# Two message-passing layers, then a batch-normalised feed-forward block over nodes

A Trainium2 kernel in raw Bass, and a series of changes to it. Each change is traced through the code, then its result is given.

Both message-passing layers run over groups of edges, Pool passing a group only when its messages are ready and counting it in `retired` when its scatter is done. A Gram pass over node chunks then gives the means and covariance from which the hidden layer's batch statistics are computed. The main pass walks chunks of up to 512 nodes: ScalarE's `prepare` and VectorE's `add_agg` build `h[0]`, which is turned, sent through `hT_table` into `hT_f` and split into high and low parts. TensorE forms the hidden layer from seven block products per pair of row blocks and accumulates the down projection, while Pool forms the block differences in `t_f` and picks norm factors into two `norm_now` slots. Explicit semaphores order all engines and DMAs, most counts naming a group, a chunk or a piece of one.

## The inputs

The reference program's inputs, by name, type and shape:

~~~text
x: float32 [50000, 256]
src: int32 [25000]
dst: int32 [25000]
edge_weight: float32 [25000]
L0_gnn_W: float32 [256, 256]
L1_gnn_W1: float32 [256, 1024]
L1_gnn_b1: float32 [1024]
L1_gnn_gamma: float32 [1024]
L1_gnn_beta: float32 [1024]
L1_gnn_W2: float32 [1024, 256]
L1_gnn_b2: float32 [256]
~~~

## The kernel

This version passes the check below. Parts that the changes do not touch are left out, as marked.

~~~python
def gnn_program(nc, x, src, dst, edge_weight, W, W1, b1, gamma, beta, W2, b2, out):
    from contextlib import ExitStack
    import concourse.bass as bass
    from concourse import mybir
    F32, F32R, I32 = mybir.dt.float32, mybir.dt.float32r, mybir.dt.int32
    ALU = mybir.AluOpType
    ACT = mybir.ActivationFunctionType
    P = 128
    N, D = x.shape
    E = src.shape[0]
    HID = W1.shape[1]
    KB = D // P
    MB = HID // P
    EPS = 1e-5
    QUAD = 4
    COLS = -(-E // (P * QUAD)) * QUAD
    GROUPS = COLS // QUAD
    FULL_EDGE_ROWS = E // COLS
    LAST_EDGES = E - FULL_EDGE_ROWS * COLS
    assert FULL_EDGE_ROWS == P - 1
    EVEN_ROWS = FULL_EDGE_ROWS // 16 * 16
    LOAD_PARTS = 16 * 3
    DUMP_ROWS = P * QUAD
    AHEAD = 4
    RING = (27, 8)
    LEAD = (29, 8)
    SPREAD = GROUPS - 4
    ROWS = 4
    CHUNK = P * ROWS
    FULL_CHUNKS = N // CHUNK
    TAIL_NODES = N - FULL_CHUNKS * CHUNK
    TAIL_ROWS = 3
    TAIL_P = TAIL_NODES // TAIL_ROWS
    assert TAIL_P * TAIL_ROWS == TAIL_NODES and TAIL_P <= P and TAIL_P % 16 == 0
    CHUNKS = FULL_CHUNKS + 1
    assert CHUNKS == 2 * GROUPS
    ZERO_PIECES = 40
    ZERO_LEN = N * D // ZERO_PIECES // P
    assert ZERO_PIECES * P * ZERO_LEN == N * D and ZERO_LEN >= DUMP_ROWS * D // P and ZERO_PIECES + AHEAD + 1 <= GROUPS
    COPY_PIECES = 10
    COPY_PARTS = 2500
    assert N * D % (COPY_PIECES * COPY_PARTS) == 0
    x1_table = nc.dram_tensor("x1_table", (N + DUMP_ROWS, D), F32, kind="Internal").ap()
    agg_table = nc.dram_tensor("agg_table", (N + DUMP_ROWS, D), F32, kind="Internal").ap()
    hT_table = nc.dram_tensor("hT_table", (2, D, CHUNK), F32, kind="Internal").ap()
    def full_chunks(table):
        return table[0:FULL_CHUNKS * CHUNK, :].rearrange("(c p j) d -> c p (j d)", p=P, j=ROWS)
    def tail_chunk(table):
        return table[FULL_CHUNKS * CHUNK:N, :].rearrange("(p j) d -> p (j d)", j=TAIL_ROWS)
    with ExitStack() as ctx:
        def sb(name, shape, dt=F32):
            return ctx.enter_context(nc.sbuf_tensor(name, shape, dt))
        def sem(name):
            return ctx.enter_context(nc.semaphore(name))
# ... lines 55 to 95 left out
        SLOT = QUAD * D
        LOADS = 4
        with ExitStack() as edge_stage:
            def edge_sb(name, shape, dt=F32):
                return edge_stage.enter_context(nc.sbuf_tensor(name, shape, dt))
# ... lines 101 to 104 left out
        BOTH_LAYERS = (RING[1] + 5) * SLOT + 2 * QUAD * QUAD * P + 2 * QUAD * P
        ring = [carve(edge_tiles, s * SLOT, QUAD, D)[0] for s in range(RING[1])]
        ring += [carve(edge_ring, s * SLOT, QUAD, D)[0] for s in range(RING[0] - RING[1])]
        EDGE_AT = RING[1] * SLOT
# ... lines 109 to 118 left out
        SQUARE = 32
        BANDS = P // SQUARE
        CB = D // SQUARE
        HALF = CHUNK // 2
        PAIRS = MB // 2
        A11, A12, A22, S1, S2, S3, S4 = range(7)
        B11, B22, B21, T1, T2, T3, T4 = range(7)
        WEIGHT_PARTS, H_PARTS = 7, 7
        HT_SIZE = H_PARTS * HALF
# ... lines 128 to 163 left out
        ps_a = ctx.enter_context(nc.psum_tensor("ps_a", [P, 4, 512], F32))
        ps_b = ctx.enter_context(nc.psum_tensor("ps_b", [P, 4, 512], F32))
# ... lines 166 to 259 left out
        class Turn:
            def __init__(self, i, per, base):
                self.i, self.per, self.base = i, per, base
            def __add__(self, d):
                return Turn(self.i, self.per, self.base + d)
            @property
            def n(self):
                return self.i * self.per + self.base if self.per else self.base
            def slot(self, slots):
                assert self.per % slots == 0
                return self.base % slots
            def use(self, slots):
                return self.i * (self.per // slots) + self.base // slots if self.per else self.base // slots
            def n_above(self, least):
                return self.per > 0 or self.base > least
            def below(self, end):
                return self.per > 0 or 0 <= self.base < end
        def turns(eng, total, head, tail, step, loop=None, per=AHEAD):
            for t in range(head):
                step(Turn(0, 0, t))
            passes = (total - head - tail) // per
            def body(i):
                for u in range(per):
                    step(Turn(i, per, head + u))
            if loop:
                loop(passes, body)
            else:
                with eng.Fori(0, passes) as i:
                    body(i)
            for t in range(head + passes * per, total):
                step(Turn(0, 0, t))
        assert LOADS == 4
        MAIN_PASSES = (CHUNKS - 1 - 3) // LOADS
        def shape_of(n):
            return (TAIL_P, TAIL_ROWS) if isinstance(n, int) and n == CHUNKS - 1 else (P, ROWS)
        def has(n, ahead):
            return not isinstance(n, int) or n + ahead < CHUNKS
        def is_first(n):
            return isinstance(n, int) and n == 0
        def following(n, s, k):
            return n + 1, (s + 1) % LOADS, (k if s < LOADS - 1 else k + 1)
        def width(n):
            return shape_of(n)[1] * P
        def turn_of(s, k):
            return 2 * k + s // 2
        def after_next(n, s, k):
            return following(*following(n, s, k))
        def third_next(n, s, k):
            return following(*after_next(n, s, k))
        def quarters(i):
            pair = ps_a[:, 2 * (i % 2):2 * (i % 2) + 2, :].rearrange("p t (v x) -> p (t v) x", v=2)
            return pair
# ... lines 312 to 324 left out
        def moved_rows(n):
            return 16 * (2 * TAIL_ROWS if isinstance(n, int) and n == CHUNKS - 1 else ROWS)
        def halves(j):
            return range(0, 2), range(2, j)
        def main_schedule(eng, step, loop=None):
            step(0, 0, 0)
            def body(i):
                for u in range(1, LOADS + 1):
                    step(LOADS * i + u, u % LOADS, i + u // LOADS)
            if loop:
                loop(MAIN_PASSES, body)
            else:
                with eng.Fori(0, MAIN_PASSES) as i:
                    body(i)
            for n in range(MAIN_PASSES * LOADS + 1, CHUNKS):
                step(n, n % LOADS, n // LOADS)
# ... lines 341 to 346 left out
        def chunk_of(table, c):
            if isinstance(c, int) and c == CHUNKS - 1:
                return tail_chunk(table)
            return full_chunks(table)[bass.ds(c, 1), :, :].rearrange("c p e -> p (c e)")
        def tile_of(tile, c):
            p, j = shape_of(c)
            return tile[0:p, 0:j, :].rearrange("p j d -> p (j d)")
        @block.sync
        def _(sp):
            sp.sem_inc(out_retired, 2)
            def pieces(table):
                return table[0:N, :].rearrange("n d -> (n d)").rearrange("(i a e) -> i a e", i=COPY_PIECES, a=COPY_PARTS)
            def copy_piece(i):
                if i >= 2:
                    sp.wait_ge(x1_copied[i % 2], 16 * (i // 2))
                sp.dma_start(pieces(x1_table)[i], pieces(x)[i]).then_inc(x1_copied[i % 2], 16)
# ... lines 363 to 371 left out
            def zero_piece(i):
                sp.wait_ge(layers[0].retired, i + AHEAD + 1)
                sp.dma_start(agg_pieces[bass.ds(i, 1), :, :].rearrange("i p e -> p (i e)"), zeros[:, :]).then_inc(agg_zeroed, 16)
            def load_w1():
                sp.dma_start(w1_f[:, :, :], W1.rearrange("(k p) n -> p k n", p=P)).then_inc(w12_loaded, 16)
            def load_w2():
                sp.dma_start(w2_f[:, :, :], W2.rearrange("(m p) n -> p m n", p=P)).then_inc(w12_loaded, 16)
# ... lines 379 to 389 left out
            def load_stats(c, s, k):
                sp.wait_ge(stats_taken, c + 1)
                sp.dma_start(tile_of(x1_in[s], c), chunk_of(x1_table, c)).then_inc(stats_loaded[s], 16)
            chunk_schedule(sp, load_stats)
            sp.wait_ge(stats_taken, CHUNKS + 2)
            def load_gram_x(t):
                s = t.slot(LOADS)
                sp.dma_start(tile_of(x1_in[s], t.n), chunk_of(x1_table, t.n)).then_inc(gram_x_loaded[s], 16)
            def load_gram_agg(t):
                s = t.slot(LOADS)
                sp.dma_start(tile_of(agg_in[s], t.n), chunk_of(agg_table, t.n)).then_inc(gram_a_loaded[s], 16)
            def load_gram(t):
                if t.n_above(LOADS - 1):
                    sp.wait_ge(gram_h, t.n + 1)
                    load_gram_x(t)
                load_gram_agg(t)
            for c in range(LOADS):
                load_gram_x(Turn(0, 0, c))
            sp.wait_ge(layers[1].retired, GROUPS + AHEAD)
            turns(sp, CHUNKS, LOADS, 4, load_gram)
            sp.wait_ge(gram_h, CHUNKS + LOADS)
            def load_main(n, s):
                sp.dma_start(tile_of(x1_in[s % 2], n), chunk_of(x1_table, n)).then_inc(main_loaded[s % 2], 16)
                sp.dma_start(tile_of(agg_in[s % 2], n), chunk_of(agg_table, n)).then_inc(main_loaded[s % 2], 16)
            def load_x1_out(n, s):
                for rows, parts, bands in band_rows(x1_table, n):
                    sp.dma_start(x1_out[s % 2][parts, bands, :], rows).then_inc(x1_out_loaded[s % 2], 16)
            def store_turned(n, s):
                columns = width(n) // BANDS
                sp.wait_ge(turned_ready, n + 1)
                by_band = hT_table[s % 2].rearrange("(c e) t -> e c t", e=SQUARE)
                for a in range(BANDS):
                    rows = h_turned[a * SQUARE:(a + 1) * SQUARE, :].rearrange("e (c t) -> e c t", c=CB)
                    sp.dma_start(by_band[:, :, a * columns:(a + 1) * columns], rows[:, :, 0:columns]).then_inc(hT_stored, 16)
            def load_hT(n, s):
                sp.wait_ge(hT_stored, 16 * BANDS * n + 16 * BANDS)
                sp.dma_start(hT_f[:, 0:KB * width(n)].rearrange("p (k t) -> p k t", k=KB),
                             hT_table[s % 2, :, 0:width(n)].rearrange("(k p) t -> p k t", p=P)).then_inc(hT_loaded, 16)
            def store(n, s, k):
                sp.wait_ge(out_ready, n + 1)
                for rows, parts, bands in band_rows(out, n):
                    sp.dma_start(rows, out_sb[s % 2][parts, bands, :]).then_inc(out_stored[s % 2], 16)
                if has(n, 3):
                    load_hT(n + 3, s + 3)
                if has(n, 2):
                    load_x1_out(n + 2, s)
                if has(n, 6):
                    sp.wait_ge(h_ready, n + 5)
                    load_main(n + 6, s + 6)
                if has(n, 4):
                    store_turned(n + 4, s)
                sp.wait_ge(out_stored[s % 2], 16 * ROWS * turn_of(s, k) + moved_rows(n))
                sp.sem_inc(out_retired, 1)
            load_main(0, 0)
            load_main(1, 1)
            store_turned(0, 0)
            load_hT(0, 0)
            load_x1_out(0, 0)
            load_x1_out(1, 1)
            for n in (2, 3):
                sp.wait_ge(h_ready, n - 1)
# ... lines 451 to 463 left out
            STORE_PASSES = (CHUNKS - 1 - 6 - 1) // LOADS
# ... lines 465 to 470 left out
        def _(pool):
# ... lines 472 to 498 left out
            def wait_message(l, t):
                pool.wait_ge(l.scatter_ready, t + 3)
                pool.wait_ge(l.message_ready, t + 3)
# ... lines 502 to 507 left out
            def gathers_before(l, t):
                return QUAD * l.lead + min(t, SPREAD) * QUAD * (GROUPS - l.lead) // SPREAD
            pool.wait_ge(ids_blank, 3)
            pool.wait_ge(dst_loaded, LOAD_PARTS)
            for l in layers:
# ... lines 513 to 516 left out
                if l.n == 0:
                    for s in range(2):
                        pool.wait_ge(x1_copied[s], 16 * COPY_PIECES // 2)
                    pool.wait_ge(dump_zeroed, 32)
                else:
                    pool.wait_ge(agg_zeroed, 16 * ZERO_PIECES)
                wait_message(l, 0)
# ... lines 524 to 526 left out
                    if t < GROUPS - 1:
                        for op in range(gathers_before(l, t), gathers_before(l, t + 1)):
                            gather(l, op)
                        wait_message(l, t + 1)
                    pool.wait_ge(l.scattered[t % 2], (t // 2 + 1) * (16 * QUAD))
                    pool.sem_inc(l.retired, 1)
            def mix_h(n, after=None):
                half = width(n) // 2
                b12, b11, b22, b21 = (hT_f[:, q * half:(q + 1) * half] for q in range(4))
                t1, t2, t3, t4 = (t_f[:, q * half:(q + 1) * half] for q in range(4))
                pool.wait_ge(hT_loaded, 16 * n + 16)
                if after is not None:
                    pool.wait_ge(hid_lo_ready, MB * after + 2)
                    if not is_first(after):
                        pool.wait_ge(down_half, after)
                if not is_first(n):
                    pool.wait_ge(hT_lo_ready, 2 * n)
                pool.tensor_tensor(t1, b12, b11, ALU.subtract).then_inc(t1_ready, 1)
                pool.tensor_tensor(t3, b22, b12, ALU.subtract)
                pool.wait_ge(t1_ready, n + 1)
                pool.tensor_tensor(t2, b22, t1, ALU.subtract).then_inc(t2_ready, 1)
                pool.wait_ge(t2_ready, n + 1)
                pool.tensor_tensor(t4, b21, t2, ALU.subtract).then_inc(t_ready, 1)
            def main(n, s, k):
                if has(n, 1):
                    mix_h(n + 1, after=n)
                if has(n, 4):
                    pick_norm(n + 4, s % 2)
            def pick_norm(c, s):
                pool.tensor_copy(norm_now[s][:, 0, :], node_rstd[:, bass.ds(c, 1), :].rearrange("p c j -> p (c j)"))
                pool.tensor_copy(norm_now[s][:, 1, :], node_shift[:, bass.ds(c, 1), :].rearrange("p c j -> p (c j)")).then_inc(norm_picked, 1)
            def gram_norm(t):
                s, (p, j) = t.slot(2), shape_of(t.n)
                r = j - 1
                pool.wait_ge(norm_picked, t.n + 1)
                pool.wait_ge(gram_x_loaded[t.slot(LOADS)], t.use(LOADS) * 16 + 16)
                pool.wait_ge(gram_h, t.n + LOADS - 1)
                pool.sem_inc(pool_gate, 1)
                pool.tensor_scalar(relu_ln[s][0:p, r, :], x1_in[t.slot(LOADS)][0:p, r, :], norm_now[s][0:p, 0, r:r + 1],
# ... lines 566 to 568 left out
            pool.wait_ge(norm_picked, CHUNKS + 2)
            pool.wait_ge(ln_ready, 1)
            pick_norm(2, 0)
            mix_h(0)
            pool.wait_ge(ln_ready, 2)
            pick_norm(3, 1)
            main_schedule(pool, main)
        @block.scalar
        def _(act):
            def load_edges(tile, ids, loaded):
                for p0, p1, cols in ((0, EVEN_ROWS, COLS), (EVEN_ROWS, FULL_EDGE_ROWS, COLS), (FULL_EDGE_ROWS, P, LAST_EDGES)):
                    act.dma_start(tile[p0:p1, 0:cols], ids[p0 * COLS:p0 * COLS + (p1 - p0) * cols].rearrange(
                        "(p c) -> p c", c=cols)).then_inc(loaded, 16)
# ... lines 582 to 590 left out
            act.wait_ge(wT_done, 1)
            act.activation(wT_hi[:, :, :].rearrange("p k o -> p (k o)"), ps_a[:, 0, 0:KB * D], ACT.Copy).then_inc(wT_ready, 1)
            for l in layers:
                act.sem_inc(l.message_ready, 2)
                act.sem_inc(l.targets_ready, 1)
            act.wait_ge(consts_ready, 2)
            def take_targets(l, t):
                s = t.slot(2)
                act.wait_ge(l.targets_spread, t.n + 1)
                act.wait_ge(l.same_ready, t.n + 1)
                act.activation(targets_sb[s], ps_a[:, 0, :], ACT.Copy).then_inc(l.targets_ready, 1)
            def std(l, t):
                s = t.slot(2)
# ... lines 604 to 622 left out
            def take_sums(l, t):
                for kb in range(KB):
                    act.wait_ge(l.summed, t.n * KB + kb + 1)
                    act.activation(summed_hi[:, kb, :], ps_a[:, 2 + kb, :], ACT.Copy).then_inc(l.sums_hi_ready, 1)
            def take_message(l, t):
                s = t.slot(2)
# ... lines 629 to 661 left out
            def gram_norm(t):
                s = t.slot(LOADS)
                act.wait_ge(norm_picked, t.n + 1)
                act.wait_ge(gram_x_loaded[s], t.use(LOADS) * 16 + 16)
                act.wait_ge(gram_h, t.n + LOADS - 1)
                relu_norm(t.n, t.slot(2), s).then_inc(gram_relu, 1)
            def gram(t):
                s = t.slot(2)
                if (t + 1).below(CHUNKS):
                    gram_norm(t + 1)
                act.wait_ge(gram_h, t.n + LOADS + 1)
                act.wait_ge(gram_used, t.n + 1)
                p, j = shape_of(t.n)
                act.activation(gram_in[s][0:p, 0:j, 0, :], h[s][0:p, 0:j, :], ACT.Copy).then_inc(gram_hi, 1)
            gram_norm(Turn(0, 0, 0))
            turns(act, CHUNKS, 0, 4, gram)
            def prepare(n, s, k, half):
                p, j = shape_of(n)
                if half == 0:
                    act.wait_ge(norm_picked, CHUNKS + n + 1)
                    act.wait_ge(main_loaded[s % 2], 32 * turn_of(s, k) + 32)
                    if not is_first(n):
                        act.wait_ge(h_ready, n)
                for r in halves(j)[half]:
                    ins = act.activation(relu_ln[0][0:p, r, :], x1_in[s % 2][0:p, r, :], ACT.Relu,
                                         scale=norm_now[s % 2][0:p, 0, r:r + 1], bias=norm_now[s % 2][0:p, 1, r:r + 1])
                if half == 1:
                    ins.then_inc(ln_ready, 1)
            prepare(0, 0, 0, 0)
            prepare(0, 0, 0, 1)
            act.wait_ge(gram_used, CHUNKS + 2)
            act.activation(gram0[:, :], ps_a[:, 0, :], ACT.Copy)
            act.activation(gram1[:, :], ps_a[:, 1, 0:D + P], ACT.Copy).then_inc(bn_act, 1)
            def take_hT(n, s):
                half = width(n) // 2
                act.wait_ge(hT_loaded, 16 * n + 16)
                act.activation(hT_hi[s % 2][:, 0:T1 * half], hT_f[:, half:4 * half], ACT.Copy).then_inc(hT_hi_ready, 1)
            def take_mixed(n, s):
                half = width(n) // 2
                act.wait_ge(t_ready, n + 1)
                act.activation(hT_hi[s % 2][:, T1 * half:H_PARTS * half], t_f[:, 0:4 * half], ACT.Copy).then_inc(hT_hi_ready, 1)
            prepare(1, 1, 0, 0)
            prepare(1, 1, 0, 1)
            take_hT(0, 0)
            take_mixed(0, 0)
            act.wait_ge(bn_pe, 4)
            act.activation(bn_std[:, :], ps_b[:, 1, 0:MB], ACT.Sqrt, bias=eps_col[:, :]).then_inc(bn_act, 1)
            def relu_hidden(n, m):
                w = width(n)
                i, lower = m // 2, m % 2
                act.wait_ge(up_done, MB * n + m + 1)
                if not lower:
                    act.wait_ge(u3_read, PAIRS * n + i + 1)
                if m >= 2 or not is_first(n):
                    act.wait_ge(hid_lo_ready, MB * n + m - 1)
                from_ps = quarters(i)[:, 1:3, 0:w // 2] if lower else quarters(i)[:, 0:4:3, 0:w // 2]
                act.activation(hid[m % 2][:, 0:w].rearrange("p (v x) -> p v x", v=2), from_ps, ACT.Relu,
                               scale=bn_scale[:, m:m + 1], bias=bn_bias[:, m:m + 1]).then_inc(hid_ready, 1)
            def hidden_high(n, m):
                w = width(n)
                if m >= 4 or not is_first(n):
                    act.wait_ge(down_done, MB * n + m - 3)
                act.wait_ge(hid_ready, MB * n + m + 1)
                act.activation(hid_hi[m % 4][:, 0:w], hid[m % 2][:, 0:w], ACT.Copy).then_inc(hid_hi_ready, 1)
            def take_p1_p5(n, i):
                half = width(n) // 2
                act.wait_ge(p1_p5_done, PAIRS * n + i + 1)
                act.activation(quarters(i)[:, 2, 0:half], quarters(i)[:, 0, 0:half], ACT.Copy)
                act.activation(p5_sb[i % 2][:, 0:half], quarters(i)[:, 1, 0:half], ACT.Copy).then_inc(p1_p5_taken, 1)
            def main(n, s, k):
                first = is_first(n)
                if not first:
                    relu_hidden(n - 1, 6)
                take_p1_p5(n, 0)
                if first:
                    prepare(*after_next(n, s, k), 0)
                    prepare(*after_next(n, s, k), 1)
                if not first:
                    hidden_high(n - 1, 6)
                    relu_hidden(n - 1, 7)
                if not first and has(n, 3):
                    prepare(*third_next(n, s, k), 0)
                if not first:
                    hidden_high(n - 1, 7)
                if has(n, 1):
                    take_hT(n + 1, s + 1)
                take_p1_p5(n, 1)
                relu_hidden(n, 0)
                hidden_high(n, 0)
                relu_hidden(n, 1)
                hidden_high(n, 1)
                relu_hidden(n, 2)
                take_p1_p5(n, 2)
                hidden_high(n, 2)
                relu_hidden(n, 3)
                hidden_high(n, 3)
                take_p1_p5(n, 3)
                relu_hidden(n, 4)
                if has(n, 1):
                    take_mixed(n + 1, s + 1)
                if first:
                    prepare(*third_next(n, s, k), 0)
                if has(n, 3):
                    prepare(*third_next(n, s, k), 1)
                hidden_high(n, 4)
                relu_hidden(n, 5)
                hidden_high(n, 5)
# ... lines 769 to 774 left out
        def _(dve):
            class Chain:
                def __init__(self):
                    self.before, self.n = 0, 0
                def then(self, ins):
                    self.n += 1
                    ins.then_inc(dve_step, 1)
                    return self.n
                def wait(self, number=None):
                    dve.wait_ge(dve_step, self.before + (self.n if number is None else number))
            chain = Chain()
            def looped(count, per, body):
                start = chain.before + chain.n
                with dve.Fori(0, count) as i:
                    chain.before, chain.n = i * per + start, 0
                    body(i)
                    assert chain.n == per, chain.n
                chain.before, chain.n = start + count * per, 0
# ... lines 793 to 852 left out
            def sums_low(l, t, kb):
                dve.wait_ge(l.sums_hi_ready, t.n * KB + kb + 1)
                dve.tensor_tensor(summed_lo[:, kb, :], ps_a[:, 2 + kb, :], summed_hi[:, kb, :].bitcast(F32),
                                  ALU.subtract).then_inc(l.sums_lo_ready, 1)
# ... lines 857 to 933 left out
            EDGE = 3
            NODE = 4
            for l in layers:
# ... lines 937 to 943 left out
                SPLIT_AT = 8
# ... lines 945 to 971 left out
                def edge_pass(i):
                    for u in range(l.ring):
                        edge_step(l, Turn(i, l.ring, first + u))
# ... lines 975 to 983 left out
            chain.wait()
            def pick_norm(c, s):
                dve.tensor_copy(norm_now[s][:, 0, :], node_rstd[:, bass.ds(c, 1), :].rearrange("p c j -> p (c j)"))
                dve.tensor_copy(norm_now[s][:, 1, :], node_shift[:, bass.ds(c, 1), :].rearrange("p c j -> p (c j)")).then_inc(norm_picked, 1)
            pick_norm(0, 0)
            pick_norm(1, 1)
            def gram_add(t):
                s, p, j = t.slot(2), *shape_of(t.n)
                dve.wait_ge(gram_relu, t.n + 1)
                dve.wait_ge(gram_last_row, t.n + 1)
                dve.wait_ge(gram_a_loaded[t.slot(LOADS)], t.use(LOADS) * 16 + 16)
                dve.wait_ge(gram_lo, t.n + 1)
                dve.scalar_tensor_tensor(h[s][0:p, 0:j, :], relu_ln[s][0:p, 0:j, :], 0.0, agg_in[t.slot(LOADS)][0:p, 0:j, :],
                                         ALU.max, ALU.add).then_inc(gram_h, 1)
                if (t + 2).below(CHUNKS):
                    pick_norm(t.n + 2, s)
            def gram(t):
                s, p, j = t.slot(2), *shape_of(t.n)
                if (t + 1).below(CHUNKS):
                    gram_add(t + 1)
                dve.wait_ge(gram_hi, t.n + 1)
                dve.tensor_tensor(gram_in[s][0:p, 0:j, 1, :], h[s][0:p, 0:j, :], gram_in[s][0:p, 0:j, 0, :].bitcast(F32),
                                  ALU.subtract).then_inc(gram_lo, 1)
            gram_add(Turn(0, 0, 0))
            turns(dve, CHUNKS, 0, 4, gram)
            pick_norm(0, 0)
            pick_norm(1, 1)
            def hT_low(n, s, mixed):
                half = width(n) // 2
                blocks = slice(T1 * half, H_PARTS * half) if mixed else slice(0, T1 * half)
                whole = t_f[:, 0:4 * half] if mixed else hT_f[:, half:4 * half]
                dve.wait_ge(hT_hi_ready, 2 * n + (2 if mixed else 1))
                dve.scalar_tensor_tensor(hT_lo[s % 2][:, blocks], whole, 1.0, hT_hi[s % 2][:, blocks].bitcast(F32),
                                         ALU.mult, ALU.subtract).then_inc(hT_lo_ready, 1)
            def add_agg(n, s, k):
                p, j = shape_of(n)
                dve.wait_ge(ln_ready, n + 1)
                dve.wait_ge(main_loaded[s % 2], 32 * turn_of(s, k) + 32)
                if not is_first(n):
                    dve.wait_ge(turned_ready, n)
                by_square = h[0].rearrange("p j d -> p (j d)").rearrange("p (c j e) -> p j c e", c=CB, e=SQUARE)
                dve.tensor_tensor(by_square[0:p, 0:j, :, :],
                                  relu_ln[0][0:p, 0:j, :].rearrange("p j (c e) -> p j c e", e=SQUARE),
                                  agg_in[s % 2][0:p, 0:j, :].rearrange("p j (c e) -> p j c e", e=SQUARE), ALU.add).then_inc(h_ready, 1)
            def turn_squares(n):
                dve.wait_ge(h_ready, n + 1)
                if not is_first(n):
                    dve.wait_ge(hT_stored, 16 * BANDS * n)
                dve.transpose(h_turned, h[0].rearrange("p j d -> p (j d)")).then_inc(turned_ready, 1)
            dve.wait_ge(gram_used, CHUNKS + 2)
            chain.then(dve.tensor_scalar(gram_sum[:, :], ps_a[:, 2, 0:D], 1.0 / N, None, ALU.mult))
            chain.wait()
            dve.scalar_tensor_tensor(mu_row[:, :], ps_a[:, 2, D:2 * D], 1.0 / N, gram_sum[:, :], ALU.mult,
                                     ALU.add).then_inc(bn_act, 1)
            dve.wait_ge(bn_act, 2)
            chain.then(dve.tensor_tensor(cov[0][:, :], gram0[:, 0:D], gram0[:, D:2 * D], ALU.add))
            chain.then(dve.tensor_tensor(cov[1][:, P:D], gram1[:, 0:P], gram1[:, D:D + P], ALU.add))
            add_agg(0, 0, 0)
            dve.wait_ge(bn_pe, 1)
            chain.wait()
            dve.tensor_scalar(mu_col[:, :], ps_b[:, 3, 0:KB], 1.0 / P, None, ALU.mult).then_inc(mu_ready, 1)
            chain.then(dve.tensor_tensor(cov[0][:, :], cov[0][:, :], ps_b[:, 0, 0:D], ALU.add))
            chain.then(dve.tensor_tensor(cov[1][:, P:D], cov[1][:, P:D], ps_b[:, 0, D:D + P], ALU.add))
            chain.wait()
            chain.then(dve.scalar_tensor_tensor(cov[0][:, :], cov[0][:, :], 1.0 / N, ps_b[:, 1, 0:D], ALU.mult, ALU.subtract))
            chain.then(dve.scalar_tensor_tensor(cov[1][:, P:D], cov[1][:, P:D], 1.0 / N, ps_b[:, 1, D + P:2 * D], ALU.mult,
                                                ALU.subtract))
            chain.wait()
            dve.tensor_scalar(cov[0][:, P:D], cov[0][:, P:D], 2.0, None, ALU.mult).then_inc(bn_act, 1)
            turn_squares(0)
            for a in range(2):
                half = slice(a * 512, (a + 1) * 512)
                dve.wait_ge(bn_pe, 2 + a)
                for i in range(KB):
                    chain.then(dve.tensor_tensor(w1_cov[:, i, half], w1_f[:, i, half], ps_a[:, 2 * i + a, :], ALU.mult))
                chain.wait()
                dve.tensor_tensor(w1_cov[:, 0, half], w1_cov[:, 0, half], w1_cov[:, 1, half], ALU.add).then_inc(bn_act, 1)
            hT_low(0, 0, False)
            hT_low(0, 0, True)
            dve.wait_ge(bn_pe, 4)
            chain.then(dve.tensor_tensor(bn_mean[:, :], ps_b[:, 2, 0:MB], b1_v, ALU.add))
            chain.wait()
            chain.then(dve.tensor_tensor(bn_mean[:, :], bn_mean[:, :], ps_b[:, 2, MB:2 * MB], ALU.add))
            dve.wait_ge(bn_act, 6)
            chain.then(dve.reciprocal(bn_scale[:, :], bn_std[:, :]))
            chain.wait()
# ... lines 1070 to 1075 left out
            def add_p5_to_u2(n, i):
                half = width(n) // 2
                dve.wait_ge(p1_p5_taken, PAIRS * n + i + 1)
                dve.wait_ge(p6_done, PAIRS * n + i + 1)
                dve.tensor_tensor(quarters(i)[:, 3, 0:half], quarters(i)[:, 2, 0:half], p5_sb[i % 2][:, 0:half], ALU.add).then_inc(u2_read, 1)
            def add_p5_to_u3(n, i):
                half = width(n) // 2
                dve.wait_ge(up_done, MB * n + 2 * i + 1)
                dve.tensor_tensor(quarters(i)[:, 1, 0:half], quarters(i)[:, 2, 0:half], p5_sb[i % 2][:, 0:half], ALU.add).then_inc(u3_read, 1)
            def hidden_low(n, m):
                w = width(n)
                dve.wait_ge(hid_hi_ready, MB * n + m + 1)
                if m >= 4 or not is_first(n):
                    dve.wait_ge(down_done, MB * n + m - 3)
                dve.scalar_tensor_tensor(hid_lo[m % 4][:, 0:w], hid[m % 2][:, 0:w], 1.0, hid_hi[m % 4][:, 0:w].bitcast(F32),
                                         ALU.mult, ALU.subtract).then_inc(hid_lo_ready, 1)
            def read_down(n, s, half):
                p = width(n) // BANDS
                bands = slice(2 * half, 2 * half + 2)
                if half == 0:
                    dve.wait_ge(out_retired, n + 1)
                    dve.wait_ge(down_half, n + 1)
                else:
                    dve.wait_ge(down_done, MB * n + MB)
                chain.then(dve.tensor_tensor(out_sb[s % 2][0:p, bands, :], ps_b[0:p, bands, 0:D],
                                             b2_bc[0:p, :].rearrange("p (a d) -> p a d", a=1).to_broadcast([p, 2, D]), ALU.add))
                chain.wait()
                dve.tensor_tensor(out_sb[s % 2][0:p, bands, :], out_sb[s % 2][0:p, bands, :], ps_b[0:p, bands, D:2 * D],
                                  ALU.add).then_inc(down_read, 1)
            def finish(n, s, k):
                p = width(n) // BANDS
                dve.wait_ge(down_read, 2 * n + 2)
                dve.wait_ge(x1_out_loaded[s % 2], 16 * ROWS * turn_of(s, k) + moved_rows(n))
                dve.scalar_tensor_tensor(out_sb[s % 2][0:p, :, :], out_sb[s % 2][0:p, :, :], 0.0, x1_out[s % 2][0:p, :, :],
                                         ALU.max, ALU.add).then_inc(out_ready, 1)
            def preceding(n, s, k):
                return n - 1, (s - 1) % LOADS, (k if s > 0 else k - 1)
            def main(n, s, k):
                first = is_first(n)
                if not first and has(n, 2):
                    turn_squares(n + 2)
                add_p5_to_u2(n, 0)
                if not first:
                    hidden_low(n - 1, 6)
                add_p5_to_u3(n, 0)
                if not first:
                    hidden_low(n - 1, 7)
                if first:
                    add_agg(*after_next(n, s, k))
                    turn_squares(n + 2)
                if has(n, 1):
                    hT_low(n + 1, s + 1, False)
                add_p5_to_u2(n, 1)
                hidden_low(n, 0)
                add_p5_to_u3(n, 1)
                hidden_low(n, 1)
                if not first:
                    read_down(n - 1, s - 1, 0)
                add_p5_to_u2(n, 2)
                if not first:
                    read_down(n - 1, s - 1, 1)
                add_p5_to_u3(n, 2)
                hidden_low(n, 2)
                hidden_low(n, 3)
                add_p5_to_u2(n, 3)
                if has(n, 1):
                    hT_low(n + 1, s + 1, True)
                if not first:
                    finish(*preceding(n, s, k))
                hidden_low(n, 4)
                add_p5_to_u3(n, 3)
                if has(n, 3):
                    add_agg(*third_next(n, s, k))
                hidden_low(n, 5)
            add_agg(1, 1, 0)
            turn_squares(1)
            main_schedule(dve, main, loop=lambda passes, body: looped(passes, 2 * LOADS, body))
            end = CHUNKS - 1, (CHUNKS - 1) % LOADS, (CHUNKS - 1) // LOADS
            hidden_low(CHUNKS - 1, MB - 2)
            hidden_low(CHUNKS - 1, MB - 1)
            read_down(*end[0:2], 0)
            read_down(*end[0:2], 1)
            finish(*end)
        @block.tensor
        def _(pe):
# ... lines 1161 to 1198 left out
            def multiply(l, t):
                s = t.slot(2)
                pe.wait_ge(l.sums_lo_ready, t.n * KB + KB)
                pe.wait_ge(l.message_ready, t.n + 1)
                terms = [(sums, weight, kb) for kb in range(KB)
# ... lines 1204 to 1235 left out
            def gram(t):
                s, p, j = t.slot(2), *shape_of(t.n)
                pe.wait_ge(gram_lo, t.n + 3)
                for r in range(j):
                    first = not t.per and t.n == 0 and r == 0
                    last = not t.per and t.n == CHUNKS - 1 and r == j - 1
                    both = gram_in[s][0:p, r, :, :].rearrange("p t d -> p (t d)")
                    pe.matmul(ps_a[:, 0, :], both[:, 0:P], both, start=first, stop=last)
                    pe.matmul(ps_a[:, 1, 0:D + P], both[:, P:D], both[:, P:2 * D], start=first, stop=last)
                    ins = pe.matmul(ps_a[:, 2, :], ones_r[0:p, :], both, start=first, stop=last)
                ins.then_inc(gram_used, 1)
            turns(pe, CHUNKS, 2, 4, gram)
            pe.wait_ge(bn_act, 2)
            pe.transpose(ps_b[:, 0, 0:P], gram0[:, D:D + P], ident[:, :])
            pe.transpose(ps_b[:, 0, P:D], gram1[:, P:D], ident[:, :])
            pe.transpose(ps_b[:, 0, D:D + P], gram1[:, D:D + P], ident[:, :])
            for k in range(KB):
                pe.matmul(ps_b[:, 1, k * D:(k + 1) * D], mu_row[0:1, k * P:(k + 1) * P], mu_row[0:1, :], start=True, stop=True)
            for k in range(KB):
                ins = pe.matmul(ps_b[:, 3, k:k + 1], mu_row[:, k * P:(k + 1) * P], ones[:, 0:1], start=True, stop=True)
            ins.then_inc(bn_pe, 1)
            def hidden_means(k):
                for m in range(MB):
                    pe.matmul(ps_b[:, 2, k * MB + m:k * MB + m + 1], w1_f[:, k, m * P:(m + 1) * P], mu_col[:, k:k + 1],
                              start=True, stop=True)
            pe.wait_ge(mu_ready, 1)
            hidden_means(0)
            pe.wait_ge(bn_act, 3)
            for a in range(2):
                half = slice(a * 512, (a + 1) * 512)
                pe.matmul(ps_a[:, a, :], cov[0][:, 0:P], w1_f[:, 0, half], start=True, stop=True)
                pe.matmul(ps_a[:, 2 + a, :], cov[0][:, P:D], w1_f[:, 0, half], start=True, stop=False)
                pe.matmul(ps_a[:, 2 + a, :], cov[1][:, P:D], w1_f[:, 1, half], start=False, stop=True).then_inc(bn_pe, 1)
            hidden_means(1)
            def product(n, s, i, number):
                weight, part, to, first = {1: (A11, B11, 0, True), 2: (A12, B21, 0, False), 3: (S4, B22, 3, False),
                                           4: (A22, T4, 2, False), 5: (S1, T1, 1, True), 6: (S2, T2, 2, False),
                                           7: (S3, T3, 2, False)}[number]
                half = width(n) // 2
                cols = slice(part * half, (part + 1) * half)
                terms = ((w1_hi, hT_hi), (w1_hi, hT_lo), (w1_lo, hT_hi))
                for t, (w_part, h_part) in enumerate(terms):
                    ins = pe.matmul(quarters(i)[:, to, 0:half], w_part[:, weight, i, :], h_part[s % 2][:, cols],
                                    start=(first and t == 0), stop=(t == len(terms) - 1), skip_group_check=True)
                return ins
            def p5(n, s, i):
# ... lines 1282 to 1286 left out
            def p1(n, s, i):
                product(n, s, i, 1).then_inc(p1_p5_done, 1)
# ... lines 1289 to 1296 left out
            def p4(n, s, i):
                pe.wait_ge(hid_ready, MB * n + 2 * i + 1)
                product(n, s, i, 4).then_inc(up_done, 1)
            def down(n, m, a):
                p = width(n) // BANDS
                if a == 0:
                    pe.wait_ge(hid_hi_ready, MB * n + m + 1)
                    pe.wait_ge(hid_lo_ready, MB * n + m + 1)
                if m == 0 and a % 2 == 0 and not is_first(n):
                    pe.wait_ge(down_read, 2 * n - 1 + a // 2)
# ... lines 1307 to 1313 left out
                elif m == MB - 1 and a == 1:
                    ins.then_inc(down_half, 1)
            LAG = 20
            def downs(n):
# ... lines 1318 to 1321 left out
            def column_sums():
                for m in range(MB):
                    pe.wait_ge(bn_act, 4 + m // 4)
                    ins = pe.matmul(ps_b[:, 1, m:m + 1], w1_cov[:, 0, m * P:(m + 1) * P], ones[:, 0:1], start=True, stop=True)
                ins.then_inc(bn_pe, 1)
            column_sums()
            pe.wait_ge(w12_split, 1)
# ... lines 1329 to 1332 left out
            ORDER = ("ddd 5 dd 1 d 4 dd 62 dd 73", "5 1 dddd 62 4 d 73", "dd 5 d 1 d 4 d 62 dd 73", "5 1 dddd 62 ddddd 4 73 d")
            def main(n, s, k):
                pieces = downs(n)
                for i in range(PAIRS):
                    for step in ORDER[i].split():
                        if step == "5":
                            p5(n, s, i)
                        elif step == "1":
                            p1(n, s, i)
                        elif step == "62":
                            p6_p2(n, s, i)
                        elif step == "73":
                            p7_p3(n, s, i)
                        elif step == "4":
                            if i > 0:
                                p4(n, s, i - 1)
                            elif not is_first(n):
                                p4(n - 1, s - 1, PAIRS - 1)
                        else:
                            for _ in step:
                                piece = next(pieces)
                                if piece:
                                    down(*piece)
                assert next(pieces, None) is None
# ... lines 1357 to 1363 left out
def kernel(x, src, dst, edge_weight, L0_gnn_W, L1_gnn_W1, L1_gnn_b1, L1_gnn_gamma, L1_gnn_beta, L1_gnn_W2, L1_gnn_b2):
# ... lines 1365 to 1372 left out
    aps = {name: nc.dram_tensor(f"in_{name}", arrays[f"in_{name}"].shape,
                                mybir.dt.from_np(arrays[f"in_{name}"].dtype), kind="ExternalInput").ap()
           for name in given}
    out = nc.dram_tensor("out", arrays["in_x"].shape, mybir.dt.float32, kind="ExternalOutput").ap()
# ... lines 1377 to 1380 left out
~~~

## The check

Each version is built for the chip and then run in the instruction-level simulator with its race detector on. The run must end, and the outputs must be finite and agree with the reference within bounds. A version can fail by a data race (a PSUM bank conflict among them), a semaphore race, a deadlock, NaN or inf, wrong values, a read of memory that it has not written, or a refusal by the build. The simulator fills memory that was never written with NaN and refuses most reads of bytes that still belong to an earlier tile.

## Change 1, to the kernel above

~~~diff
--- before.py
+++ after.py
@@ -530,15 +530,11 @@
                         wait_message(l, t + 1)
                     pool.wait_ge(l.scattered[t % 2], (t // 2 + 1) * (16 * QUAD))
                     pool.sem_inc(l.retired, 1)
-            def mix_h(n, after=None):
+            def mix_h(n):
                 half = width(n) // 2
                 b12, b11, b22, b21 = (hT_f[:, q * half:(q + 1) * half] for q in range(4))
                 t1, t2, t3, t4 = (t_f[:, q * half:(q + 1) * half] for q in range(4))
                 pool.wait_ge(hT_loaded, 16 * n + 16)
-                if after is not None:
-                    pool.wait_ge(hid_lo_ready, MB * after + 2)
-                    if not is_first(after):
-                        pool.wait_ge(down_half, after)
                 if not is_first(n):
                     pool.wait_ge(hT_lo_ready, 2 * n)
                 pool.tensor_tensor(t1, b12, b11, ALU.subtract).then_inc(t1_ready, 1)
@@ -549,7 +545,7 @@
                 pool.tensor_tensor(t4, b21, t2, ALU.subtract).then_inc(t_ready, 1)
             def main(n, s, k):
                 if has(n, 1):
-                    mix_h(n + 1, after=n)
+                    mix_h(n + 1)
                 if has(n, 4):
                     pick_norm(n + 4, s % 2)
             def pick_norm(c, s):
@@ -743,8 +739,6 @@
                     prepare(*third_next(n, s, k), 0)
                 if not first:
                     hidden_high(n - 1, 7)
-                if has(n, 1):
-                    take_hT(n + 1, s + 1)
                 take_p1_p5(n, 1)
                 relu_hidden(n, 0)
                 hidden_high(n, 0)
@@ -754,6 +748,8 @@
                 take_p1_p5(n, 2)
                 hidden_high(n, 2)
                 relu_hidden(n, 3)
+                if has(n, 1):
+                    take_hT(n + 1, s + 1)
                 hidden_high(n, 3)
                 take_p1_p5(n, 3)
                 relu_hidden(n, 4)
@@ -1123,8 +1119,6 @@
                 if first:
                     add_agg(*after_next(n, s, k))
                     turn_squares(n + 2)
-                if has(n, 1):
-                    hT_low(n + 1, s + 1, False)
                 add_p5_to_u2(n, 1)
                 hidden_low(n, 0)
                 add_p5_to_u3(n, 1)
@@ -1137,6 +1131,8 @@
                 add_p5_to_u3(n, 2)
                 hidden_low(n, 2)
                 hidden_low(n, 3)
+                if has(n, 1):
+                    hT_low(n + 1, s + 1, False)
                 add_p5_to_u2(n, 3)
                 if has(n, 1):
                     hT_low(n + 1, s + 1, True)
~~~

The change drops the `hid_lo_ready` and `down_half` waits from `mix_h` on Pool and moves `take_hT` and the unmixed `hT_low` for the next chunk later in their engines' turns. Two things are to be checked: whether `pick_norm(n + 4, s % 2)` overwrites `norm_now` only after `prepare` has finished reading it for chunk n + 2, and whether `hT_f` is reloaded only after the moved reads.

In Pool's `main` at n = 0, `pick_norm(n + 4, s % 2)` writes `norm_now[0]`. In ScalarE's `main` at n = 0, `prepare(*after_next(n, s, k), 0)` reads that slot for chunk 2, behind `h_ready` 2. In that turn Pool's waits on other engines ahead of its write are now `hT_loaded` 32 and `hT_lo_ready` 2. The latter comes from the two `hT_low` calls of chunk 0, ahead of VectorE's `main`. Chunk 1's load goes back through `hT_stored` to `add_agg` of chunk 1, the same call whose `h_ready` only then releases the read. The removed `hid_lo_ready` wait reached `hidden_high(n, 1)`, issued behind both halves of `prepare`. Write and read are now unordered, so chunk 2 can be scaled with chunk 4's factors.

In `store`, `load_hT(n + 3, s + 3)` follows `out_ready` n + 1, raised by `finish` in VectorE's turn n + 1. Both `hT_low` calls of chunk n + 2 stand ahead of it, behind `hT_hi_ready` 2n + 5 and 2n + 6 from `take_hT` and `take_mixed`. The moved reads are covered there; the race is on `norm_now`.

Verdict: it fails with a data race.

Result: the version failed with a data race.

~~~text
RaceCondition: Single-core race (core 0)
WRITE(norm_now0) without proper synchronization with prior op READ(norm_now0) which is Activation instruction #1405, but this WRITE is only synchronized with Activation instructions through #1402.
Prior Instruction I-5401 : ACT Activation wait:S[h_ready]>=2 out=[dt.float32@late_set+4096:[[7168, 128], [1, 256]]] in=[dt.float32@x1_rows_set:[[4096, 128], [1, 256]], dt.float32@norm_now0_set+4:[[8, 128], [1, 1]], dt.float32@norm_now0_set:[[8, 128], [1, 1]], 0] func=ActivationFunctionType.Relu 
Current Instruction I-3673 :  PL TensorCopy out=[dt.float32@norm_now0_set:[[8, 128], [1, 4]]] in=[dt.float32@node_rstd_set+16:[[392, 128], [1, 4]]] 
~~~

## Change 2, to the kernel above

~~~diff
--- before.py
+++ after.py
@@ -1134,21 +1134,19 @@
                 add_p5_to_u2(n, 2)
                 if not first:
                     read_down(n - 1, s - 1, 1)
+                hidden_low(n, 2)
                 add_p5_to_u3(n, 2)
-                hidden_low(n, 2)
+                if not first:
+                    finish(*preceding(n, s, k))
                 hidden_low(n, 3)
+                if has(n, 1):
+                    hT_low(n + 1, s + 1, False)
                 add_p5_to_u2(n, 3)
+                hidden_low(n, 4)
                 if has(n, 1):
                     hT_low(n + 1, s + 1, True)
-                if not first:
-                    finish(*preceding(n, s, k))
-                hidden_low(n, 4)
                 add_p5_to_u3(n, 3)
-                if has(n, 3):
-                    add_agg(*third_next(n, s, k))
                 hidden_low(n, 5)
-            add_agg(1, 1, 0)
-            turn_squares(1)
             main_schedule(dve, main, loop=lambda passes, body: looped(passes, 2 * LOADS, body))
             end = CHUNKS - 1, (CHUNKS - 1) % LOADS, (CHUNKS - 1) // LOADS
             hidden_low(CHUNKS - 1, MB - 2)
@@ -1250,23 +1248,23 @@
             pe.transpose(ps_b[:, 0, P:D], gram1[:, P:D], ident[:, :])
             pe.transpose(ps_b[:, 0, D:D + P], gram1[:, D:D + P], ident[:, :])
             for k in range(KB):
-                pe.matmul(ps_b[:, 1, k * D:(k + 1) * D], mu_row[0:1, k * P:(k + 1) * P], mu_row[0:1, :], start=True, stop=True)
+                pe.matmul(ps_b[:, 1 + k, 0:D], mu_row[0:1, k * P:(k + 1) * P], mu_row[0:1, :], start=True, stop=True)
             for k in range(KB):
                 ins = pe.matmul(ps_b[:, 3, k:k + 1], mu_row[:, k * P:(k + 1) * P], ones[:, 0:1], start=True, stop=True)
             ins.then_inc(bn_pe, 1)
-            def hidden_means(k):
-                for m in range(MB):
-                    pe.matmul(ps_b[:, 2, k * MB + m:k * MB + m + 1], w1_f[:, k, m * P:(m + 1) * P], mu_col[:, k:k + 1],
-                              start=True, stop=True)
-            pe.wait_ge(mu_ready, 1)
-            hidden_means(0)
             pe.wait_ge(bn_act, 3)
-            for a in range(2):
-                half = slice(a * 512, (a + 1) * 512)
-                pe.matmul(ps_a[:, a, :], cov[0][:, 0:P], w1_f[:, 0, half], start=True, stop=True)
-                pe.matmul(ps_a[:, 2 + a, :], cov[0][:, P:D], w1_f[:, 0, half], start=True, stop=False)
-                pe.matmul(ps_a[:, 2 + a, :], cov[1][:, P:D], w1_f[:, 1, half], start=False, stop=True).then_inc(bn_pe, 1)
-            hidden_means(1)
+            pe.transpose(ps_b[:, 0, 0:P], cov[0][:, P:D], ident[:, :]).then_inc(bn_pe, 1)
+            pe.wait_ge(bn_act, 4)
+            for i in range(KB):
+                for a in range(2):
+                    for k in range(KB):
+                        ins = pe.matmul(ps_a[:, 2 * i + a, :], cov[k][:, i * P:(i + 1) * P], w1_f[:, k, a * 512:(a + 1) * 512],
+                                        start=(k == 0), stop=(k == KB - 1))
+                ins.then_inc(bn_pe, 1)
+            for m in range(MB):
+                for k in range(KB):
+                    ins = pe.matmul(ps_b[:, 2, m:m + 1], w1_f[:, k, m * P:(m + 1) * P], mu_col[:, k:k + 1],
+                                    start=(k == 0), stop=(k == KB - 1))
             def product(n, s, i, number):
                 weight, part, to, first = {1: (A11, B11, 0, True), 2: (A12, B21, 0, False), 3: (S4, B22, 3, False),
                                            4: (A22, T4, 2, False), 5: (S1, T1, 1, True), 6: (S2, T2, 2, False),
~~~

The change reorders the vector engine's turn, deleting and adding `hT_low`, `finish` and `add_agg` calls, and rewrites the tensor engine's covariance and hidden-mean matmuls. Two things are to be checked: whether every `ps_a` and `ps_b` column read on a `bn_pe` count was written by the matmuls behind that count, and whether the remaining `add_agg` calls raise `h_ready` to every value waited for.

The first `bn_pe` increment now covers `ps_b[:, 1 + k, 0:D]`, while VectorE still reads `ps_b[:, 1, D + P:2 * D]`, columns of bank 1 that the second product has left. The transpose makes `bn_pe` 2, so `dve.wait_ge(bn_pe, 2 + a)` passes at a = 0 with `ps_a` still holding Gram sums, and `bn_act` reaches 4. Those stale columns would spoil numbers. The matmuls behind `bn_act` 4 do worse: at i = 0, k = 1, `cov[k][:, i * P:(i + 1) * P]` is columns 0 to 127 of `cov[1]`. VectorE's covariance steps fill `cov[1][:, P:D]`, columns 128 to 255, and the transposed block stays in `ps_b`. TensorE reads SBUF bytes this stage has not written.

`add_agg` is left for chunks 0 and 2. `prepare` of chunk 2 waits for `h_ready` 2, chunk 0 gives 1, and `add_agg` of chunk 2 waits for `ln_ready` 3 from that `prepare`: a circle. ScalarE enters it only behind `act.wait_ge(bn_pe, 4)`, which needs the i = 1 matmuls, so the unwritten read is met first.

Verdict: it reads memory that it has not written, or goes out of bounds.

Result: the version read memory that it had not written, or went out of bounds.

~~~text
RuntimeError: Attempt to read data for sbuf tensor hid_rows (id: 68) accessed memory that's potentially conflicting with
  - edge_rows (line 100, 
~~~

## Change 3, to the kernel above

~~~diff
--- before.py
+++ after.py
@@ -530,15 +530,11 @@
                         wait_message(l, t + 1)
                     pool.wait_ge(l.scattered[t % 2], (t // 2 + 1) * (16 * QUAD))
                     pool.sem_inc(l.retired, 1)
-            def mix_h(n, after=None):
+            def mix_h(n):
                 half = width(n) // 2
                 b12, b11, b22, b21 = (hT_f[:, q * half:(q + 1) * half] for q in range(4))
                 t1, t2, t3, t4 = (t_f[:, q * half:(q + 1) * half] for q in range(4))
                 pool.wait_ge(hT_loaded, 16 * n + 16)
-                if after is not None:
-                    pool.wait_ge(hid_lo_ready, MB * after + 2)
-                    if not is_first(after):
-                        pool.wait_ge(down_half, after)
                 if not is_first(n):
                     pool.wait_ge(hT_lo_ready, 2 * n)
                 pool.tensor_tensor(t1, b12, b11, ALU.subtract).then_inc(t1_ready, 1)
@@ -549,8 +545,9 @@
                 pool.tensor_tensor(t4, b21, t2, ALU.subtract).then_inc(t_ready, 1)
             def main(n, s, k):
                 if has(n, 1):
-                    mix_h(n + 1, after=n)
+                    mix_h(n + 1)
                 if has(n, 4):
+                    pool.wait_ge(ln_ready, n + 3)
                     pick_norm(n + 4, s % 2)
             def pick_norm(c, s):
                 pool.tensor_copy(norm_now[s][:, 0, :], node_rstd[:, bass.ds(c, 1), :].rearrange("p c j -> p (c j)"))
@@ -743,8 +740,6 @@
                     prepare(*third_next(n, s, k), 0)
                 if not first:
                     hidden_high(n - 1, 7)
-                if has(n, 1):
-                    take_hT(n + 1, s + 1)
                 take_p1_p5(n, 1)
                 relu_hidden(n, 0)
                 hidden_high(n, 0)
@@ -754,6 +749,8 @@
                 take_p1_p5(n, 2)
                 hidden_high(n, 2)
                 relu_hidden(n, 3)
+                if has(n, 1):
+                    take_hT(n + 1, s + 1)
                 hidden_high(n, 3)
                 take_p1_p5(n, 3)
                 relu_hidden(n, 4)
@@ -1123,8 +1120,6 @@
                 if first:
                     add_agg(*after_next(n, s, k))
                     turn_squares(n + 2)
-                if has(n, 1):
-                    hT_low(n + 1, s + 1, False)
                 add_p5_to_u2(n, 1)
                 hidden_low(n, 0)
                 add_p5_to_u3(n, 1)
@@ -1137,6 +1132,8 @@
                 add_p5_to_u3(n, 2)
                 hidden_low(n, 2)
                 hidden_low(n, 3)
+                if has(n, 1):
+                    hT_low(n + 1, s + 1, False)
                 add_p5_to_u2(n, 3)
                 if has(n, 1):
                     hT_low(n + 1, s + 1, True)
~~~

The change drops two waits from `mix_h`, adds a Pool wait on `ln_ready` before `pick_norm`, and moves `take_hT` and the unmixed `hT_low` later in the turn. Two things are to be checked: whether `mix_h` rewrites `t_f` only after `take_mixed` and `hT_low` have read it, and whether `ln_ready` at n + 3 is reachable and covers the last `prepare` read of that `norm_now` slot.

`t_f` is written by `mix_h` and read by `take_mixed` and the mixed `hT_low`. For chunk n, `take_hT` makes `hT_hi_ready` 2n + 1 and `take_mixed` 2n + 2. The mixed `hT_low` waits for 2n + 2 and, with the unmixed call still ahead of it, raises `hT_lo_ready` to 2n + 2. `mix_h(n + 1)` waits for exactly 2(n + 1), so both reads of chunk n are over. The moved reads of `hT_f` also stay ahead of `finish`, whose `out_ready` releases the reloads in `store`; chunk 2's load, ahead of `store`, is in lines left out.

Half 1 of `prepare` raises `ln_ready` once per chunk, so n + 3 is chunk n + 2. The increment sits on its last activation, and the Trainium skill's PSUM page states that ScalarE's queue is strict FIFO. Every read of that slot therefore precedes Pool's write.

The count is reachable. `prepare` of chunk n + 2 needs `norm_picked` CHUNKS + n + 3, given by Pool in turn n - 2 or before `main`. It runs in ScalarE's turn n - 1 (turn 0 for chunk 2), and any `mix_h` it stands behind precedes this Pool wait.

Verdict: it passes the check.

Result: the version passed the check.

## Change 4, to the kernel above

~~~diff
--- before.py
+++ after.py
@@ -407,7 +407,7 @@
                 load_gram_x(Turn(0, 0, c))
             sp.wait_ge(layers[1].retired, GROUPS + AHEAD)
             turns(sp, CHUNKS, LOADS, 4, load_gram)
-            sp.wait_ge(gram_h, CHUNKS + LOADS)
+            sp.wait_ge(gram_h, CHUNKS + LOADS - 1)
             def load_main(n, s):
                 sp.dma_start(tile_of(x1_in[s % 2], n), chunk_of(x1_table, n)).then_inc(main_loaded[s % 2], 16)
                 sp.dma_start(tile_of(agg_in[s % 2], n), chunk_of(agg_table, n)).then_inc(main_loaded[s % 2], 16)
@@ -441,6 +441,7 @@
                 sp.wait_ge(out_stored[s % 2], 16 * ROWS * turn_of(s, k) + moved_rows(n))
                 sp.sem_inc(out_retired, 1)
             load_main(0, 0)
+            sp.wait_ge(gram_h, CHUNKS + LOADS)
             load_main(1, 1)
             store_turned(0, 0)
             load_hT(0, 0)
@@ -700,11 +701,13 @@
                 half = width(n) // 2
                 act.wait_ge(t_ready, n + 1)
                 act.activation(hT_hi[s % 2][:, T1 * half:H_PARTS * half], t_f[:, 0:4 * half], ACT.Copy).then_inc(hT_hi_ready, 1)
+            prepare(0, 0, 0, 0)
+            prepare(0, 0, 0, 1)
             prepare(1, 1, 0, 0)
             prepare(1, 1, 0, 1)
             take_hT(0, 0)
             take_mixed(0, 0)
-            act.wait_ge(bn_pe, 4)
+            act.wait_ge(bn_pe, 3 + KB)
             act.activation(bn_std[:, :], ps_b[:, 1, 0:MB], ACT.Sqrt, bias=eps_col[:, :]).then_inc(bn_act, 1)
             def relu_hidden(n, m):
                 w = width(n)
@@ -733,18 +736,13 @@
                 if not first:
                     relu_hidden(n - 1, 6)
                 take_p1_p5(n, 0)
-                if first:
-                    prepare(*after_next(n, s, k), 0)
-                    prepare(*after_next(n, s, k), 1)
                 if not first:
                     hidden_high(n - 1, 6)
                     relu_hidden(n - 1, 7)
-                if not first and has(n, 3):
-                    prepare(*third_next(n, s, k), 0)
+                if has(n, 2):
+                    prepare(*after_next(n, s, k), 0)
                 if not first:
                     hidden_high(n - 1, 7)
-                if has(n, 1):
-                    take_hT(n + 1, s + 1)
                 take_p1_p5(n, 1)
                 relu_hidden(n, 0)
                 hidden_high(n, 0)
@@ -754,6 +752,8 @@
                 take_p1_p5(n, 2)
                 hidden_high(n, 2)
                 relu_hidden(n, 3)
+                if has(n, 1):
+                    take_hT(n + 1, s + 1)
                 hidden_high(n, 3)
                 take_p1_p5(n, 3)
                 relu_hidden(n, 4)
@@ -995,8 +995,7 @@
                 dve.wait_ge(gram_lo, t.n + 1)
                 dve.scalar_tensor_tensor(h[s][0:p, 0:j, :], relu_ln[s][0:p, 0:j, :], 0.0, agg_in[t.slot(LOADS)][0:p, 0:j, :],
                                          ALU.max, ALU.add).then_inc(gram_h, 1)
-                if (t + 2).below(CHUNKS):
-                    pick_norm(t.n + 2, s)
+                pick_norm(t.n + 2 if (t + 2).below(CHUNKS) else t.n + 2 - CHUNKS, s)
             def gram(t):
                 s, p, j = t.slot(2), *shape_of(t.n)
                 if (t + 1).below(CHUNKS):
@@ -1006,8 +1005,6 @@
                                   ALU.subtract).then_inc(gram_lo, 1)
             gram_add(Turn(0, 0, 0))
             turns(dve, CHUNKS, 0, 4, gram)
-            pick_norm(0, 0)
-            pick_norm(1, 1)
             def hT_low(n, s, mixed):
                 half = width(n) // 2
                 blocks = slice(T1 * half, H_PARTS * half) if mixed else slice(0, T1 * half)
@@ -1030,6 +1027,8 @@
                 if not is_first(n):
                     dve.wait_ge(hT_stored, 16 * BANDS * n)
                 dve.transpose(h_turned, h[0].rearrange("p j d -> p (j d)")).then_inc(turned_ready, 1)
+            dve.wait_ge(gram_lo, CHUNKS + 1)
+            add_agg(0, 0, 0)
             dve.wait_ge(gram_used, CHUNKS + 2)
             chain.then(dve.tensor_scalar(gram_sum[:, :], ps_a[:, 2, 0:D], 1.0 / N, None, ALU.mult))
             chain.wait()
@@ -1038,7 +1037,7 @@
             dve.wait_ge(bn_act, 2)
             chain.then(dve.tensor_tensor(cov[0][:, :], gram0[:, 0:D], gram0[:, D:2 * D], ALU.add))
             chain.then(dve.tensor_tensor(cov[1][:, P:D], gram1[:, 0:P], gram1[:, D:D + P], ALU.add))
-            add_agg(0, 0, 0)
+            turn_squares(0)
             dve.wait_ge(bn_pe, 1)
             chain.wait()
             dve.tensor_scalar(mu_col[:, :], ps_b[:, 3, 0:KB], 1.0 / P, None, ALU.mult).then_inc(mu_ready, 1)
@@ -1050,7 +1049,7 @@
                                                 ALU.subtract))
             chain.wait()
             dve.tensor_scalar(cov[0][:, P:D], cov[0][:, P:D], 2.0, None, ALU.mult).then_inc(bn_act, 1)
-            turn_squares(0)
+            add_agg(1, 1, 0)
             for a in range(2):
                 half = slice(a * 512, (a + 1) * 512)
                 dve.wait_ge(bn_pe, 2 + a)
@@ -1059,6 +1058,7 @@
                 chain.wait()
                 dve.tensor_tensor(w1_cov[:, 0, half], w1_cov[:, 0, half], w1_cov[:, 1, half], ALU.add).then_inc(bn_act, 1)
             hT_low(0, 0, False)
+            turn_squares(1)
             hT_low(0, 0, True)
             dve.wait_ge(bn_pe, 4)
             chain.then(dve.tensor_tensor(bn_mean[:, :], ps_b[:, 2, 0:MB], b1_v, ALU.add))
@@ -1123,8 +1123,6 @@
                 if first:
                     add_agg(*after_next(n, s, k))
                     turn_squares(n + 2)
-                if has(n, 1):
-                    hT_low(n + 1, s + 1, False)
                 add_p5_to_u2(n, 1)
                 hidden_low(n, 0)
                 add_p5_to_u3(n, 1)
@@ -1137,6 +1135,8 @@
                 add_p5_to_u3(n, 2)
                 hidden_low(n, 2)
                 hidden_low(n, 3)
+                if has(n, 1):
+                    hT_low(n + 1, s + 1, False)
                 add_p5_to_u2(n, 3)
                 if has(n, 1):
                     hT_low(n + 1, s + 1, True)
@@ -1147,8 +1147,6 @@
                 if has(n, 3):
                     add_agg(*third_next(n, s, k))
                 hidden_low(n, 5)
-            add_agg(1, 1, 0)
-            turn_squares(1)
             main_schedule(dve, main, loop=lambda passes, body: looped(passes, 2 * LOADS, body))
             end = CHUNKS - 1, (CHUNKS - 1) % LOADS, (CHUNKS - 1) // LOADS
             hidden_low(CHUNKS - 1, MB - 2)
~~~

The change starts the first chunks' loads, norms and `add_agg` earlier, shifts `prepare`, `take_hT` and `hT_low` within the turn, and waits for `bn_pe` at `3 + KB`. Two things are to be checked: whether the tensor engine raises `bn_pe` to `3 + KB` before anything depends on that wait, and whether both halves of `prepare` run for each chunk before the `ln_ready` count that releases its `add_agg`.

`bn_pe` is raised once behind the mean columns, twice in the loop over `a` and once by `column_sums`: 4. With KB = 2, `3 + KB` is 5. ScalarE would stall there before `bn_std`, whose increment makes the `bn_act` 6 that VectorE waits for. The added `prepare` calls for chunk 0 stand ahead of that wait, so they run first.

The pair for chunk 0 ahead of `act.wait_ge(gram_used, CHUNKS + 2)` remains, and a second pair follows it. The two raise `ln_ready` to 1 and 2, so `add_agg` of chunk 1, which waits for 2, is released by chunk 0. In turn 0 chunk 2 gets half 0 only, a later fault.

The first pair's `ln_ready` 1 also passes `pool.wait_ge(ln_ready, 1)`, and `pick_norm(2, 0)` overwrites `norm_now[0]`, making `norm_picked` CHUNKS + 3. The second pair reads `norm_now[0]` behind `norm_picked` CHUNKS + 1 and `main_loaded[0]` 32, both already met by the first pair. No wait orders it against Pool's write: chunk 0 can be scaled with chunk 2's factors.

Verdict: it fails with a data race.

Result: the version failed with a data race.

~~~text
RaceCondition: Single-core race (core 0)
READ(norm_now0) without proper synchronization with prior op WRITE(norm_now0) which is Pool instruction #901, but this READ is only synchronized with Pool instructions through #900.
Prior Instruction I-3654 :  PL TensorCopy wait:S[ln_ready]>=1 out=[dt.float32@norm_now0_set:[[8, 128], [1, 4]]] in=[dt.float32@node_rstd_set+8:[[392, 128], [1, 4]]] 
Current Instruction I-5419 : ACT Activation wait:S[main_loaded0]>=32 out=[dt.float32@late_set+4096:[[7168, 128], [1, 256]]] in=[dt.float32@x1_rows_set:[[4096, 128], [1, 256]], dt.float32@norm_now0_set+4:[[8, 128], [1, 1]], dt.float32@norm_now0_set:[[8, 128], [1, 1]], 0] func=ActivationFunctionType.Relu 
~~~
